# A change to a kernel

A Trainium2 kernel in raw Bass. Each change is traced through the code before it is run; then its result is given, and at the end why.

## The inputs

From the reference program:

~~~python
kernel_name = 'mk_flamingo_gated_d1_seqx_r8_c8f56e'
~~~

The reference program's inputs, by name, type and shape:

~~~text
x: float32 [4, 512, 128]
ctx_1024: float32 [4, 77, 128]
g_xattn: float32 [1]
g_ffn: float32 [1]
L0_xattn_Wq: float32 [128, 128]
L0_xattn_bq: float32 [128]
L0_xattn_Wk: float32 [128, 128]
L0_xattn_bk: float32 [128]
L0_xattn_Wv: float32 [128, 128]
L0_xattn_bv: float32 [128]
L0_xattn_Wo: float32 [128, 128]
L0_xattn_bo: float32 [128]
L0_ffn_Wqkv: float32 [6, 128, 3072]
L0_ffn_q_scale: float32 [6, 64]
L0_ffn_k_scale: float32 [6, 64]
L0_ffn_Wo: float32 [6, 1024, 128]
L0_ffn_ln_g: float32 [6, 128]
L0_ffn_ln_b: float32 [6, 128]
L0_ffn_W1: float32 [6, 128, 682]
L0_ffn_b1: float32 [6, 682]
L0_ffn_W2: float32 [6, 341, 128]
L0_ffn_b2: float32 [6, 128]
~~~

## The kernel

This version passes the check below. Parts that the changes do not touch are left out, as marked.

~~~python
from contextlib import ExitStack
import numpy as np
import concourse.bass as bass
from concourse import mybir
F32 = mybir.dt.float32
BF16 = mybir.dt.bfloat16
ALU = mybir.AluOpType
ACT = mybir.ActivationFunctionType
AX = mybir.AxisListType
P = 128
B, N, C = 4, 512, 128
CTX = 77
DEPTH, HEADS, DH, WIN = 6, 16, 64, 32
INNER = HEADS * DH
DFF = 341
TPG = N // P
GROUPS = DEPTH * B
HALVES = 2
UPG = TPG * HALVES
UNITS = GROUPS * UPG
HU = HEADS // HALVES
HP = HU // 2
UW = HU * DH
NW = P // WIN
BLK = [(0, 128), (128, 128), (256, DFF - 256)]
KO = INNER // P
LN_EPS = 1e-5
NORM_MIN = 1e-12
LN_SHIFT = 2.0 ** 16
SLOTS = UNITS + 22
RINGS = 3
HALF = N // 2
VS = 6
# ... lines 34 to 57 left out
def build(nc, x_in, ctx_in, g_xattn, g_ffn, Wq, bq, Wk, bk, Wv, bv, Wo_x, bo, Wqkv, q_scale, k_scale,
          Wo, ln_g, ln_b, W1, b1, W2, b2, rope_in, mats_in, mask_in, out):
    ctx = ExitStack()
    with ctx:
        def sb(name, shape, dt=F32):
            return ctx.enter_context(nc.sbuf_tensor(name, shape, dt))
        def sem(name):
            return ctx.enter_context(nc.semaphore(name))
        QK = [ctx.enter_context(nc.psum_tensor(f"qk_bank{i}", [P, 2 * UW], F32)) for i in range(2)]
        SC_BANK = ctx.enter_context(nc.psum_tensor("sc_bank", [P, UW], F32))
        RING = [ctx.enter_context(nc.psum_tensor(f"ring_bank{i}", [P, UW], F32)) for i in range(RINGS)]
# ... lines 69 to 77 left out
        wo = sb("wo", [P, 2, KO, C])
        w1 = sb("w1", [P, DFF + len(BLK) * P])
        w2 = sb("w2", [P, len(BLK), C])
        cols = sb("cols", [P, DEPTH, 9])
# ... lines 82 to 112 left out
        def take(start, groups, width):
            return free[:, start:start + groups * width].rearrange("p (a c) -> p a c", c=width)
# ... lines 115 to 142 left out
        w_dma = sem("w_dma")
        w1_dma = sem("w1_dma")
        w2_dma = sem("w2_dma")
        cols_dma = sem("cols_dma")
# ... lines 147 to 221 left out
        def heads(ap, d=DH):
            return ap.rearrange("p (h d) -> p h d", d=d)
        def spread(ap, n):
            return ap.unsqueeze(2).to_broadcast([P, ap.shape[1], n])
        def place(u):
            g, s = u // UPG, u % UPG
            return g, g // B, g % B, s // HALVES, s % HALVES
        def vw_count(u):
            return 16 * sum(2 * NW + (2 if v % UPG >= HALVES else 0) for v in range(u % 2, u + 1, 2))
        turns = {}
        def made(name, i):
            turn = turns[name, i]
            return ring_made[turn % RINGS], turn // RINGS + 1
        def evicted(name, i):
            turn = turns[name, i]
            return ring_read[turn % RINGS], turn // RINGS + 1
        block = ctx.enter_context(nc.Block())
        @block.tensor
        def _(pe):
# ... lines 241 to 308 left out
            def turn(name, i):
                turns[name, i] = len(turns)
                return turns[name, i]
# ... lines 312 to 328 left out
            def values(u):
                if not 0 <= u < UNITS:
                    return
                g, layer, b, t, half = place(u)
                i = turn("v", u)
                cut = 2 * INNER + half * UW
                pe.wait_ge(ring_read[i % RINGS], i // RINGS)
                pe.matmul(RING[i % RINGS][:, :], xT[:, b, t * P:(t + 1) * P], wqkv[:, layer % 2, cut:cut + UW],
                          start=True, stop=True).then_inc(ring_made[i % RINGS], 1)
            def transpose_q(u):
                if not 0 <= u < UNITS:
                    return
                i = turn("q", u)
                pe.wait_ge(ring_read[i % RINGS], i // RINGS)
                pe.wait_ge(q_summed, u + 1)
                for k in range(HP):
                    mm = pe.transpose(RING[i % RINGS][:, k * P:(k + 1) * P], turned[:, u % 2, 0, k * P:(k + 1) * P],
                                      ident[:, :])
                mm.then_inc(ring_made[i % RINGS], 1)
            def transpose_k(u):
                if not 0 <= u < UNITS:
                    return
                i = turn("k", u)
                pe.wait_ge(ring_read[i % RINGS], i // RINGS)
                pe.wait_ge(k_summed, u + 1)
                for k in range(HP):
                    mm = pe.transpose(RING[i % RINGS][:, k * P:(k + 1) * P], turned[:, u % 2, 2, k * P:(k + 1) * P],
                                      ident[:, :])
                mm.then_inc(ring_made[i % RINGS], 1)
            def scores(u):
                if not 0 <= u < UNITS:
                    return
                g, layer, b, t, half = place(u)
                pe.wait_ge(mask_done, u + 1)
                pe.wait_ge(*evicted("q", u))
                for k in range(HP):
                    for w in range(NW):
                        c0 = P * t + WIN * w
                        mm = pe.matmul(heads(SC_BANK[WIN * w:WIN * (w + 1), k * P:(k + 1) * P]),
                                       qT[:, u % 2, k, WIN * w:WIN * (w + 1)],
                                       kB[:, HP * half + k, :, c0:c0 + 2 * WIN], start=False, stop=True,
                                       tile_position=(0, WIN * w), skip_group_check=True)
                mm.then_inc(score_mm, 1)
            def transpose_p(u):
                if not 0 <= u < UNITS:
                    return
                i = turn("p", u)
                pe.wait_ge(ring_read[i % RINGS], i // RINGS)
                pe.wait_ge(exp_done, u + 1)
                for k in range(HP):
                    mm = pe.transpose(RING[i % RINGS][:, k * P:(k + 1) * P], pr[:, u % 2, k * P:(k + 1) * P], ident[:, :])
                mm.then_inc(ring_made[i % RINGS], 1)
            def attend(u):
                if not 0 <= u < UNITS:
                    return
                i = turn("pv", u)
                pe.wait_ge(vw_dma[u % 2], vw_count(u))
                pe.wait_ge(ring_read[i % RINGS], i // RINGS)
                pe.wait_ge(*evicted("p", u))
                for k in range(HP):
                    for w in range(NW):
                        mm = pe.matmul(heads(RING[i % RINGS][WIN * w:WIN * (w + 1), k * P:(k + 1) * P]),
                                       pT[:, u % 2, k, WIN * w:WIN * (w + 1)],
                                       vw[:, u % 2, w, :, k * DH:(k + 1) * DH], start=True, stop=True,
                                       tile_position=(0, WIN * w))
                mm.then_inc(ring_made[i % RINGS], 1)
            def transpose_o(u):
                if not 0 <= u < UNITS:
                    return
                i = turn("o", u)
                pe.wait_ge(ring_read[i % RINGS], i // RINGS)
                pe.wait_ge(*evicted("pv", u))
                for k in range(HP):
                    mm = pe.transpose(RING[i % RINGS][:, k * P:(k + 1) * P], o[:, u % 2, k * P:(k + 1) * P], ident[:, :])
                mm.then_inc(ring_made[i % RINGS], 1)
            def project_out(g, h):
                if not 0 <= g < GROUPS:
                    return
                layer = g // B
                i = turn(f"y{h}", g)
                pe.wait_ge(ring_read[i % RINGS], i // RINGS)
                pe.wait_ge(*evicted("o", UPG * g + UPG // 2 * (h + 1) - 1))
                for k in range(KO):
                    mm = pe.matmul(RING[i % RINGS][:, 0:HALF], wo[:, layer % 2, k, :], oT[:, k, HALF * h:HALF * (h + 1)],
                                   start=(k == 0), stop=(k == KO - 1))
                mm.then_inc(ring_made[i % RINGS], 1)
            def fold_bias(g):
                if not 0 <= g < GROUPS or g % B > 0:
                    return
                layer = g // B
                i = turn("fold", g)
                if g == 0:
                    pe.wait_ge(cols_dma, 16 * 9)
                    pe.wait_ge(w1_pad, 1)
                pe.wait_ge(w1_dma, 16 * (layer + 1))
                pe.wait_ge(ring_read[i % RINGS], i // RINGS)
                for j in range(2):
                    for k in range(3):
                        mm = pe.matmul(RING[i % RINGS][:, 3 * j + k:3 * j + k + 1], w1[:, DFF * j + k * P:DFF * j + (k + 1) * P],
                                       cols[:, layer, 1:2], start=True, stop=True)
                mm.then_inc(ring_made[i % RINGS], 1)
            def mean(g):
                if not 0 <= g < GROUPS:
                    return
                i = turn("mean", g)
                pe.wait_ge(ring_read[i % RINGS], i // RINGS)
                pe.wait_ge(*evicted("y1", g))
                pe.matmul(RING[i % RINGS][:, :], mean_w[:, :], xT[:, g % B, 0:N],
                          start=True, stop=True).then_inc(ring_made[i % RINGS], 1)
            def variance(g):
                if not 0 <= g < GROUPS:
                    return
                i = turn("var", g)
                pe.wait_ge(ring_read[i % RINGS], i // RINGS)
                pe.wait_ge(dsq_done, g + 1)
                pe.matmul(RING[i % RINGS][:, :], mean_w[:, :], dsq[:, :],
                          start=True, stop=True).then_inc(ring_made[i % RINGS], 1)
            def up(name, j, g, k):
                if not 0 <= g < GROUPS:
                    return
                i = turn(f"{name}{k}", g)
                pe.wait_ge(ring_read[i % RINGS], i // RINGS)
                pe.wait_ge(xn_done, g + 1)
                pe.matmul(RING[i % RINGS][:, :], w1[:, DFF * j + k * P:DFF * j + (k + 1) * P], xnT[:, :],
                          start=True, stop=True).then_inc(ring_made[i % RINGS], 1)
            def down(g):
                if not 0 <= g < GROUPS:
                    return
                i = turn("down", g)
                pe.wait_ge(w2_dma, 16 * 2 * (g // B + 1))
                pe.wait_ge(ring_read[i % RINGS], i // RINGS)
                pe.wait_ge(*evicted("a1", g))
                for k, (r, m) in enumerate(BLK):
                    mm = pe.matmul(RING[i % RINGS][:, :], w2[0:m, k, :], uT[0:m, k, :],
                                   start=(k == 0), stop=(k == len(BLK) - 1))
                mm.then_inc(ring_made[i % RINGS], 1)
            def transpose_out(g):
                if not GROUPS - B <= g < GROUPS:
                    return
                i = turn("out", g)
                pe.wait_ge(ring_read[i % RINGS], i // RINGS)
                pe.wait_ge(*evicted("down", g))
                for t in range(TPG):
                    mm = pe.transpose(RING[i % RINGS][:, t * P:(t + 1) * P], xnT[:, t * P:(t + 1) * P], ident[:, :])
                mm.then_inc(ring_made[i % RINGS], 1)
            for n in range(SLOTS):
                g, s = n // UPG, n % UPG
                queries_keys(n)
                attend(n - 5)
                values(n)
                transpose_o(n - 6)
                scores(n - 3)
                transpose_p(n - 4)
                if s == 0:
                    fold_bias(g - 2)
                    mean(g - 2)
                if s == 3:
                    up("gate", 1, g - 2, 0)
                    up("gate", 1, g - 2, 2)
                transpose_k(n - 2)
                if s == 1:
                    variance(g - 2)
                if s == 2:
                    project_out(g - 1, 0)
                if s == 3:
                    up("gate", 1, g - 2, 1)
                    up("a", 0, g - 2, 0)
                if s == 4:
                    up("a", 0, g - 2, 2)
                if s == 5:
                    up("a", 0, g - 2, 1)
                if s == 6:
                    project_out(g - 1, 1)
                if s == 7:
                    down(g - 2)
                if s == 0:
                    transpose_out(g - 3)
                transpose_q(n - 2)
        @block.scalar
        def _(act):
            act.wait_ge(wxT_mm, 1)
            act.activation(wxT[:, :, :].rearrange("p a c -> p (a c)"), ps[0][:, :], ACT.Copy).then_inc(wxT_ev, 1)
            act.wait_ge(ctxT_mm, 1)
            act.activation(ctxT[:, :, :].rearrange("p b s -> p (b s)"), ps[1][:, 0:B * CTX], ACT.Copy).then_inc(ctxT_ev, 1)
            act.wait_ge(small_dma, 16 * 6)
            act.activation(tg[:, :], gcol[:, :], ACT.Tanh).then_inc(tanh_ready, 1)
            act.wait_ge(kx_mm, 1)
            act.activation(kxT[:, :, :].rearrange("p b s -> p (b s)"), ps[2][:, 0:B * CTX], ACT.Identity,
                           bias=bcol[:, 1:2]).then_inc(kx_ev, 1)
            act.wait_ge(vx_mm, 1)
            act.activation(vx[:, :, :].rearrange("p b c -> p (b c)"), ps[3][0:CTX, :], ACT.Copy).then_inc(vx_ev, 1)
            act.wait_ge(cst_ready, 4)
            act.wait_ge(mats_dma, 16 * 2)
            for pair in range(B // 2):
                for j in range(2):
                    act.wait_ge(a_xnT, 2 * pair + j + 1)
                    act.activation(xnT_x[j], ps[4 * j][:, :], ACT.Copy).then_inc(a_xnTev, 1)
                for j in range(2):
                    act.wait_ge(a_q, 2 * pair + j + 1)
                    act.activation(q_x[j], ps[4 * j + 1][:, :], ACT.Identity, bias=bcol[:, 0:1]).then_inc(a_qev, 1)
                for j in range(2):
                    act.wait_ge(a_sub, 2 * pair + j + 1)
                    act.activation(pr_x[j], pr_x[j], ACT.Exp, scale=float(C) ** -0.5).then_inc(a_exp, 1)
                for j in range(2):
                    act.wait_ge(a_pT, 2 * pair + j + 1)
                    act.activation(pT_x[j][0:CTX, :], ps[4 * j + 3][0:CTX, :], ACT.Copy).then_inc(a_pTev, 1)
                for j in range(2):
                    act.wait_ge(a_rT, 2 * pair + j + 1)
                    act.activation(rT_x[j], ps[4 * j + 1][:, :], ACT.Copy).then_inc(a_rTev, 1)
                for j in range(2):
                    b = 2 * pair + j
                    act.wait_ge(b_xT, b + 1)
                    act.activation(xT[0:64, b, 0:N], ps[4 * j + 1][0:64, :], ACT.Copy).then_inc(xT_ready, 1)
                    act.activation(xT[64:C, b, 1:N + 1], ps[4 * j + 1][64:C, :], ACT.Copy).then_inc(xT_ready, 1)
            act.preload_act_table_set("natural_log_exp_and_others")
            act.wait_ge(zero_ready, 2)
            def squares(u):
                if not 0 <= u < UNITS:
                    return
                act.wait_ge(ss_done, u)
                act.wait_ge(qk_mm, u + 1)
                act.activation(sq[:, :], QK[u % 2][:, :], ACT.Square).then_inc(sq_done, 1)
            def copy_v(u):
                if not 0 <= u < UNITS:
                    return
                i = turns["v", u]
                if u >= VS - 2:
                    act.wait_ge(vw_dma[u % 2], vw_count(u - VS + 2))
                act.wait_ge(ring_made[i % RINGS], i // RINGS + 1)
                act.activation(vs[:, u % VS], RING[i % RINGS][:, :].rearrange("p (k h d) -> p h k d", h=2, d=DH),
                               ACT.Copy).then_inc(ring_read[i % RINGS], 1)
            def norm_seed(u):
                if not 0 <= u < UNITS:
                    return
                act.wait_ge(ssm_done, u + 1)
                act.activation(lnn[:, u % 2, :], ssm[:, u % 2, :], ACT.Ln, scale=LN_SHIFT).then_inc(ln_done, 1)
                act.wait_ge(ln_done, u + 1)
                act.activation(seed[:, u % 2, :], lnn[:, u % 2, :], ACT.Exp, bias=shift_back[:, 0:1],
                               scale=-0.5).then_inc(seed_done, 1)
            def copy_qT(u):
                if not 0 <= u < UNITS:
                    return
                i = turns["q", u]
                act.wait_ge(score_mm, past(u - 1))
                act.wait_ge(ring_made[i % RINGS], i // RINGS + 1)
                act.activation(flat(qT[:, u % 2]), RING[i % RINGS][:, :], ACT.Copy).then_inc(ring_read[i % RINGS], 1)
            def copy_kB(u):
                if not 0 <= u < UNITS:
                    return
                g, layer, b, t, half = place(u)
                i = turns["k", u]
                act.wait_ge(ring_made[i % RINGS], i // RINGS + 1)
                for h in range(2):
                    ev = act.activation(kB[64 * h:64 * h + 64, HP * half:HP * half + HP, h, WIN + P * t:WIN + P * t + P],
                                        RING[i % RINGS][64 * h:64 * h + 64, :].rearrange("p (k q) -> p k q", q=P), ACT.Copy)
                ev.then_inc(ring_read[i % RINGS], 1)
            def fill_mask(u):
                if not 0 <= u < UNITS:
                    return
                if u == 0:
                    act.wait_ge(sc_open, 1)
                act.wait_ge(sub_done, u)
                act.activation(heads(SC_BANK[:, :]), mask_f[:, min(u % UPG // HALVES, 1), :].unsqueeze(1).to_broadcast(
                    [P, HU, 2 * WIN]), ACT.Copy).then_inc(mask_done, 1)
            def exponentials(u):
                if not 0 <= u < UNITS:
                    return
                act.wait_ge(sub_done, u + 1)
                act.activation(pr[:, u % 2, :], pr[:, u % 2, :], ACT.Exp).then_inc(exp_done, 1)
            def copy_pT(u):
                if not 0 <= u < UNITS:
                    return
                i = turns["p", u]
                if u >= 2:
                    act.wait_ge(*made("pv", u - 2))
                act.wait_ge(ring_made[i % RINGS], i // RINGS + 1)
                act.activation(flat(pT[:, u % 2]), RING[i % RINGS][:, :], ACT.Copy).then_inc(ring_read[i % RINGS], 1)
            def copy_oT(u):
                if not 0 <= u < UNITS:
                    return
                g, layer, b, t, half = place(u)
                i = turns["o", u]
                if g > 0:
                    act.wait_ge(*made(f"y{t // 2}", g - 1))
                act.wait_ge(ring_made[i % RINGS], i // RINGS + 1)
                act.activation(oT[:, HP * half:HP * half + HP, t * P:(t + 1) * P],
                               RING[i % RINGS][:, :].rearrange("p (k q) -> p k q", q=P),
                               ACT.Copy).then_inc(ring_read[i % RINGS], 1)
            def square_d(g):
                if not 0 <= g < GROUPS:
                    return
                act.wait_ge(*evicted("mean", g))
                act.activation(dsq[:, :], dT[:, :], ACT.Square).then_inc(dsq_done, 1)
            def rstd_seed(g):
                if not 0 <= g < GROUPS:
                    return
                act.wait_ge(*evicted("var", g))
                act.activation(rstd[:, :], dsq[:, :], ACT.Ln).then_inc(f_ln, 1)
                act.wait_ge(f_ln, g + 1)
                act.activation(rstd[:, :], rstd[:, :], ACT.Exp, scale=-0.5).then_inc(f_seeded, 1)
                act.wait_ge(f_seeded, g + 1)
                act.activation(xnT[:, :], rstd[:, :], ACT.Square, scale=0.5 ** 0.5).then_inc(f_half, 1)
            def gelu_table(g):
                if 0 <= g < GROUPS:
                    act.preload_act_table(ACT.Gelu)
            def exp_table(g):
                if 0 <= g < GROUPS:
                    act.preload_act_table_set("natural_log_exp_and_others")
            def gelu(g, k):
                if not 0 <= g < GROUPS:
                    return
                i, m = turns[f"gate{k}", g], BLK[k][1]
                act.wait_ge(*evicted("fold", g - g % B))
                act.wait_ge(ring_made[i % RINGS], i // RINGS + 1)
                act.activation(uT[0:m, k, :], RING[i % RINGS][0:m, :], ACT.Gelu,
                               bias=b1f[0:m, g // B % 2, 3 + k:4 + k]).then_inc(ring_read[i % RINGS], 1)
# ... lines 645 to 669 left out
        def _(dve):
# ... lines 671 to 724 left out
            def sum_squares(u):
                if not 0 <= u < UNITS:
                    return
                dve.wait_ge(sq_done, u + 1)
                dve.tensor_reduce(ss[:, :], heads(sq[:, :]), AX.X, ALU.add).then_inc(ss_done, 1)
            def clamp_squares(u):
                if not 0 <= u < UNITS:
                    return
                dve.wait_ge(ss_done, u + 1)
                dve.tensor_scalar(ssm[:, u % 2, :], ss[:, :], NORM_MIN ** 2, None, ALU.max).then_inc(ssm_done, 1)
            def newton(u):
                if not 0 <= u < UNITS:
                    return
                sd, r = seed[:, u % 2, :], rn[:, u % 2, :]
                dve.wait_ge(seed_done, u + 1)
                dve.scalar_tensor_tensor(out=step[:, :], in0=sd, scalar=-0.5, in1=sd,
                                         op0=ALU.mult, op1=ALU.mult).then_inc(newton_done, 1)
                dve.wait_ge(newton_done, 2 * u + 1)
                dve.tensor_tensor(step[:, :], step[:, :], ssm[:, u % 2, :], ALU.mult).then_inc(newton_done, 1)
                dve.wait_ge(newton_done, 2 * u + 2)
                dve.scalar_tensor_tensor(out=r, in0=step[:, :], scalar=1.5, in1=sd,
                                         op0=ALU.add, op1=ALU.mult).then_inc(rn_done, 1)
            def scale_k(u):
                if not 0 <= u < UNITS:
                    return
                dve.wait_ge(k_turned, past(2 * (u - 1)))
                dve.wait_ge(rn_done, u + 1)
                dve.tensor_tensor(heads(qkn[:, u % 2, UW:]), heads(QK[u % 2][:, UW:]), spread(rn[:, u % 2, HU:], DH),
                                  ALU.mult).then_inc(kn_done, 1)
            def scale_q(u):
                if not 0 <= u < UNITS:
                    return
                dve.wait_ge(q_turned, past(2 * (u - 1)))
                dve.wait_ge(rn_done, u + 1)
                dve.tensor_tensor(heads(qkn[:, u % 2, 0:UW]), heads(QK[u % 2][:, 0:UW]), spread(rn[:, u % 2, 0:HU], DH),
                                  ALU.mult).then_inc(qn_done, 1)
            def maxima(u):
                if not 0 <= u < UNITS:
                    return
                dve.wait_ge(score_mm, u + 1)
                dve.tensor_reduce(mx[:, u % 2, :], heads(SC_BANK[:, :]), AX.X, ALU.max).then_inc(max_done, 1)
            def less_maxima(u):
                if not 0 <= u < UNITS:
                    return
                if u >= 2:
                    dve.wait_ge(*evicted("p", u - 2))
                dve.wait_ge(max_done, u + 1)
                dve.tensor_tensor(heads(pr[:, u % 2, :]), heads(SC_BANK[:, :]), spread(mx[:, u % 2, :], DH),
                                  ALU.subtract).then_inc(sub_done, 1)
            def sum_p(u):
                if not 0 <= u < UNITS:
                    return
                dve.wait_ge(exp_done, u + 1)
                dve.tensor_reduce(rs[:, u % 2, :], heads(pr[:, u % 2, :]), AX.X, ALU.add).then_inc(sum_done, 1)
            def invert_sum(u):
                if not 0 <= u < UNITS:
                    return
                if u >= 2:
                    dve.wait_ge(*evicted("pv", u - 2))
                dve.wait_ge(sum_done, u + 1)
                dve.reciprocal(rr[:, u % 2, :], rs[:, u % 2, :]).then_inc(rec_done, 1)
            def scale_o(u):
                if not 0 <= u < UNITS:
                    return
                if u >= 2:
                    dve.wait_ge(*evicted("o", u - 2))
                i = turns["pv", u]
                dve.wait_ge(rec_done, u + 1)
                dve.wait_ge(ring_made[i % RINGS], i // RINGS + 1)
                dve.tensor_tensor(heads(o[:, u % 2, :]), heads(RING[i % RINGS][:, :]), spread(rr[:, u % 2, :], DH),
                                  ALU.mult).then_inc(ring_read[i % RINGS], 1)
            def add_attention(g, h):
                if not 0 <= g < GROUPS:
                    return
                i = turns[f"y{h}", g]
                low, high = xT[0:64, g % B, HALF * h:HALF * (h + 1)], xT[64:C, g % B, HALF * h + 1:HALF * (h + 1) + 1]
                dve.wait_ge(ring_made[i % RINGS], i // RINGS + 1)
                dve.tensor_tensor(low, low, RING[i % RINGS][0:64, 0:HALF], ALU.add)
                dve.tensor_tensor(high, high, RING[i % RINGS][64:C, 0:HALF], ALU.add).then_inc(ring_read[i % RINGS], 1)
            def add_bias(g):
                if not 0 <= g < GROUPS or g % B > 0:
                    return
                i, layer = turns["fold", g], g // B
                dve.wait_ge(ring_made[i % RINGS], i // RINGS + 1)
                dve.tensor_tensor(b1f[:, layer % 2, :], RING[i % RINGS][:, 0:6], cols[:, layer, 2:8],
                                  ALU.add).then_inc(ring_read[i % RINGS], 1)
            def centre(g):
                if not 0 <= g < GROUPS:
                    return
                i = turns["mean", g]
                dve.wait_ge(ring_made[i % RINGS], i // RINGS + 1)
                dve.tensor_tensor(dT[:, :], RING[i % RINGS][:, :], xT[:, g % B, 0:N],
                                  ALU.subtract).then_inc(ring_read[i % RINGS], 1)
            def add_eps(g):
                if not 0 <= g < GROUPS:
                    return
                i = turns["var", g]
                dve.wait_ge(ring_made[i % RINGS], i // RINGS + 1)
                dve.tensor_scalar(dsq[:, :], RING[i % RINGS][:, :], LN_EPS, None,
                                  ALU.add).then_inc(ring_read[i % RINGS], 1)
            def rstd_newton(g):
                if not 0 <= g < GROUPS:
                    return
                dve.wait_ge(f_half, g + 1)
                dve.tensor_tensor(dsq[:, :], dsq[:, :], xnT[:, :], ALU.mult).then_inc(f_newton, 1)
                dve.wait_ge(f_newton, g + 1)
                dve.scalar_tensor_tensor(out=rstd[:, :], in0=dsq[:, :], scalar=1.5, in1=rstd[:, :],
                                         op0=ALU.subtract, op1=ALU.mult).then_inc(rstd_done, 1)
            def layer_norm(g):
                if not 0 <= g < GROUPS:
                    return
                dve.wait_ge(rstd_done, g + 1)
                dve.scalar_tensor_tensor(out=xnT[:, :], in0=dT[:, :], scalar=cols[:, g // B, 0:1], in1=rstd[:, :],
                                         op0=ALU.mult, op1=ALU.mult).then_inc(xn_done, 1)
            def gated(g, k):
                if not 0 <= g < GROUPS:
                    return
                i, m = turns[f"a{k}", g], BLK[k][1]
                dve.wait_ge(*evicted(f"gate{k}", g))
                dve.wait_ge(ring_made[i % RINGS], i // RINGS + 1)
                dve.scalar_tensor_tensor(out=uT[0:m, k, :], in0=RING[i % RINGS][0:m, :],
                                         scalar=b1f[0:m, g // B % 2, k:k + 1], in1=uT[0:m, k, :],
                                         op0=ALU.add, op1=ALU.mult).then_inc(ring_read[i % RINGS], 1)
            def add_ffn(g):
                if not 0 <= g < GROUPS:
                    return
                i, layer = turns["down", g], g // B
                low, high = xT[0:64, g % B, 0:N], xT[64:C, g % B, 1:N + 1]
                to = (xnT[0:64, :], xnT[64:C, :]) if layer == DEPTH - 1 else (low, high)
                dve.wait_ge(ring_made[i % RINGS], i // RINGS + 1)
                dve.scalar_tensor_tensor(out=to[0], in0=RING[i % RINGS][0:64, :], scalar=cols[0:64, layer, 8:9], in1=low,
                                         op0=ALU.add, op1=ALU.add)
                dve.scalar_tensor_tensor(out=to[1], in0=RING[i % RINGS][64:C, :], scalar=cols[64:C, layer, 8:9], in1=high,
                                         op0=ALU.add, op1=ALU.add).then_inc(ring_read[i % RINGS], 1)
            def finish(g):
                if not GROUPS - B <= g < GROUPS:
                    return
                i, b = turns["out", g], g % B
                rows = x1[:, TPG * b:TPG * (b + 1), :].rearrange("p t c -> p (t c)")
                dve.wait_ge(ring_made[i % RINGS], i // RINGS + 1)
                dve.scalar_tensor_tensor(out=rows, in0=RING[i % RINGS][:, :], scalar=tg[:, 1:2], in1=rows,
                                         op0=ALU.mult, op1=ALU.add).then_inc(ring_read[i % RINGS], 1)
            for n in range(SLOTS):
                g, s = n // UPG, n % UPG
                sum_p(n - 5)
                newton(n - 2)
                scale_k(n - 2)
                maxima(n - 4)
                invert_sum(n - 5)
                less_maxima(n - 4)
                if s == 1:
                    add_bias(g - 2)
                    centre(g - 2)
                if s == 2:
                    add_eps(g - 2)
                if s == 5:
                    gated(g - 2, 2)
                if s == 6:
                    gated(g - 2, 1)
                sum_squares(n - 1)
                if s == 0:
                    add_ffn(g - 3)
                clamp_squares(n - 1)
                if s == 3:
                    add_attention(g - 1, 0)
                    rstd_newton(g - 2)
                if s == 7:
                    add_attention(g - 1, 1)
                scale_q(n - 2)
                scale_o(n - 5)
                if s == 3:
                    layer_norm(g - 2)
                if s == 4:
                    gated(g - 2, 0)
                if s == 1:
                    finish(g - 3)
        @block.gpsimd
        def _(pool):
            pool.memset(cols[:, :, :], 0.0).then_inc(zero_ready, 1)
            pool.memset(w1[:, 2 * DFF:], 0.0).then_inc(w1_pad, 1)
            pool.memset(kB[:, :, :, :], 0.0).then_inc(zero_ready, 1)
            pool.wait_ge(cst_ready, 3)
            for pair in range(B // 2):
                for stat, rst in ((a_stat, a_rstd), (b_stat, b_rstd)):
                    for j in range(2):
                        b = 2 * pair + j
                        pool.wait_ge(stat, 2 * TPG * b + 2 * TPG)
                        pool.tensor_scalar(vare_x[j], mv_x[j][:, :, 1], LN_EPS, None, ALU.add).then_inc(rst, 1)
                        pool.wait_ge(rst, 2 * b + 1)
                        pool.tensor_tensor(rstd_x[j], vare_x[j], minus_half[:, 0:TPG], ALU.pow).then_inc(rst, 1)
            pool.wait_ge(cst_dma, 16)
            pool.wait_ge(scale_dma, 16 * 6)
            for t in range(TPG):
                pool.tensor_tensor(tables[:, 0, t, :], rope[:, t, :], scales[:, 0, :], ALU.mult).then_inc(table_ready, 1)
            pool.wait_ge(b_xT, B)
            pool.memset(free, 0.0).then_inc(vw_zero, 1)
            halves = lambda ap: ap.rearrange("p (h a d) -> p h a d", a=2, d=DH // 2)
            def turn_by_cos(u, i):
                g, layer, b, t, half = place(u)
                table = tables[:, layer % 2, t, 2 * DH * i:2 * DH * i + DH]
                return pool.tensor_tensor(heads(turned[:, u % 2, 2 * i, :]), heads(qkn[:, u % 2, i * UW:(i + 1) * UW]),
                                          table.unsqueeze(1).to_broadcast([P, HU, DH]), ALU.mult)
            def turn_by_sin(u, i):
                g, layer, b, t, half = place(u)
                table = tables[:, layer % 2, t, 2 * DH * i + DH:2 * DH * (i + 1)]
                return pool.tensor_tensor(
                    halves(turned[:, u % 2, 2 * i + 1, :]), halves(qkn[:, u % 2, i * UW:(i + 1) * UW])[:, :, ::-1, :],
                    table.rearrange("p (a d) -> p a d", a=2).unsqueeze(1).to_broadcast([P, HU, 2, DH // 2]), ALU.mult)
            def turn_q(u):
                if not 0 <= u < UNITS:
                    return
                if u >= 2:
                    pool.wait_ge(*evicted("q", u - 2))
                pool.wait_ge(qn_done, u + 1)
                turn_by_cos(u, 0).then_inc(q_turned, 1)
                turn_by_sin(u, 0).then_inc(q_turned, 1)
            def turn_k(u):
                if not 0 <= u < UNITS:
                    return
                if u >= 2:
                    pool.wait_ge(*evicted("k", u - 2))
                if u % (UPG * B) == 0:
                    pool.wait_ge(table_ready, TPG * (u // (UPG * B) + 1))
                pool.wait_ge(kn_done, u + 1)
                turn_by_cos(u, 1).then_inc(k_turned, 1)
                turn_by_sin(u, 1).then_inc(k_turned, 1)
            def sum_q(u):
                if not 0 <= u < UNITS:
                    return
                pool.wait_ge(q_turned, 2 * u + 2)
                q = turned[:, u % 2, 0, :]
                pool.tensor_tensor(q, q, turned[:, u % 2, 1, :], ALU.add).then_inc(q_summed, 1)
            def sum_k(u):
                if not 0 <= u < UNITS:
                    return
                pool.wait_ge(k_turned, 2 * u + 2)
                k = turned[:, u % 2, 2, :]
                pool.tensor_tensor(k, k, turned[:, u % 2, 3, :], ALU.add).then_inc(k_summed, 1)
            def next_table(g):
                if not 0 <= g < GROUPS - B:
                    return
                layer, part = g // B + 1, g % B
                if part == 0:
                    pool.wait_ge(scale_dma, 16 * 6 * (g // B + 2))
                pool.tensor_tensor(tables[:, (g // B + 1) % 2, part, :], rope[:, part, :], scales[:, layer % 2, :],
                                   ALU.mult).then_inc(table_ready, 1)
            for n in range(SLOTS):
                g, s = n // UPG, n % UPG
                turn_k(n)
                sum_k(n)
                turn_q(n)
                sum_q(n)
                if s == 4:
                    next_table(g)
        @block.sync
        def _(sp):
            xt = x_in.rearrange("b (t p) c -> p (b t) c", p=P)
            half = B * TPG // 2
            sp.dma_start(x1[:, 0:half, :], xt[:, 0:half, :]).then_inc(x_dma[0], 16)
            sp.dma_start(ident[:, :], mats_in).then_inc(mats_dma, 16)
            sp.dma_start(mask_f[:, :, :], mask_in).then_inc(mats_dma, 16)
            sp.dma_start(ctx_sb[:, :, :], ctx_in.rearrange("b s c -> s b c")).then_inc(wx_dma, 16)
            for i, w in enumerate((Wq, Wk, Wv, Wo_x)):
                sp.dma_start(wx_in[:, i, :], w).then_inc(wx_dma, 16)
            sp.dma_start(bcol[:, 0:1], bq.unsqueeze(1)).then_inc(small_dma, 16)
            sp.dma_start(bcol[:, 1:2], bk.unsqueeze(1)).then_inc(small_dma, 16)
            sp.dma_start(brow[:, 0, :], bv.unsqueeze(0)).then_inc(small_dma, 16)
            sp.dma_start(brow[:, 1, :], bo.unsqueeze(0)).then_inc(small_dma, 16)
            sp.dma_start(gcol[:, 0:1], g_xattn.unsqueeze(0).to_broadcast([P, 1])).then_inc(small_dma, 16)
            sp.dma_start(gcol[:, 1:2], g_ffn.unsqueeze(0).to_broadcast([P, 1])).then_inc(small_dma, 16)
            sp.dma_start(x1[:, half:, :], xt[:, half:, :]).then_inc(x_dma[1], 16)
            sp.dma_start(rope[:, :, :], rope_in).then_inc(cst_dma, 16)
            def layer_scales(layer):
                h = DH // 2
                for i, s in enumerate((q_scale, k_scale)):
                    for dst, src in ((0, 0), (DH, h), (DH + h, 0)):
                        n = DH if dst == 0 else h
                        sp.dma_start(scales[:, layer % 2, 2 * DH * i + dst:2 * DH * i + dst + n],
                                     s[layer:layer + 1, src:src + n].to_broadcast([P, n])).then_inc(scale_dma, 16)
            layer_scales(0)
            sp.dma_start(wqkv[:, 0, :], Wqkv[0]).then_inc(w_dma, 16)
            sp.dma_start(wo[:, 0, :, :], Wo[0].rearrange("(k p) n -> p k n", p=P)).then_inc(w_dma, 16)
            sp.dma_start(w1[:, 0:2 * DFF], W1[0]).then_inc(w1_dma, 16)
            def second_weights(layer):
                sp.dma_start(w2[:, 0:2, :], W2[layer, 0:2 * P, :].rearrange("(i p) n -> p i n", p=P)).then_inc(w2_dma, 16)
                sp.dma_start(w2[0:DFF - 2 * P, 2, :], W2[layer, 2 * P:DFF, :]).then_inc(w2_dma, 16)
            second_weights(0)
            sp.wait_ge(zero_ready, 1)
            with nc.allow_non_contiguous_dma(reason="a few bias columns"):
                sp.dma_start(cols[:, :, 0], ln_g.rearrange("l p -> p l")).then_inc(cols_dma, 16)
                sp.dma_start(cols[:, :, 1], ln_b.rearrange("l p -> p l")).then_inc(cols_dma, 16)
                sp.dma_start(cols[:, :, 8], b2.rearrange("l p -> p l")).then_inc(cols_dma, 16)
                for half in range(2):
                    for i, (r, m) in enumerate(BLK):
                        sp.dma_start(cols[0:m, :, 2 + 3 * half + i],
                                     b1[:, DFF * half + r:DFF * half + r + m].rearrange("l p -> p l")
                                     ).then_inc(cols_dma, 16)
            def v_copies(u):
                if not 0 <= u < UNITS:
                    return
                k, s = u % 2, u % UPG
                src = vs[:, u % VS]
                rows = lambda ap: ap.rearrange("p a d -> p (a d)")
                if u == 0:
                    sp.wait_ge(vw_zero, 1)
                sp.wait_ge(*evicted("v", u))
                if u >= 2:
                    sp.wait_ge(*made("pv", u - 2))
                for h in range(2):
                    for w in range(NW):
                        if w > 0:
                            sp.dma_start(vw[64 * h:64 * h + 64, k, w, h, :],
                                         rows(src[WIN * (w - 1):WIN * (w + 1), h])).then_inc(vw_dma[k], 16)
                            continue
                        sp.dma_start(vw[64 * h + WIN:64 * h + 64, k, w, h, :],
                                     rows(src[0:WIN, h])).then_inc(vw_dma[k], 16)
                        if s >= HALVES:
                            sp.dma_start(vw[64 * h:64 * h + WIN, k, w, h, :],
                                         rows(vs[P - WIN:P, (u - 2) % VS, h])).then_inc(vw_dma[k], 16)
            def next_projections(g):
                if not 0 <= g < GROUPS - B:
                    return
                q = INNER * 3 // 4
                layer, part = g // B + 1, g % B
                if layer > 1:
                    sp.wait_ge(*evicted("y1", B * (layer - 1) - 1))
                sp.dma_start(wqkv[:, layer % 2, part * q:(part + 1) * q],
                             Wqkv[layer, :, part * q:(part + 1) * q]).then_inc(w_dma, 16)
                sp.dma_start(wo[:, layer % 2, 2 * part:2 * part + 2, :],
                             Wo[layer, 2 * P * part:2 * P * (part + 1), :].rearrange("(k p) n -> p k n", p=P)
                             ).then_inc(w_dma, 16)
            def next_ffn(g):
                if not 0 <= g < GROUPS - B or g % B != B - 1:
                    return
                layer = g // B + 1
                sp.wait_ge(*evicted("a1", g))
                sp.dma_start(w1[:, 0:2 * DFF], W1[layer]).then_inc(w1_dma, 16)
                sp.wait_ge(*evicted("down", g))
                second_weights(layer)
            for n in range(SLOTS):
                g, s = n // UPG, n % UPG
                if s == 0 and g % B == 0 and g < GROUPS - B:
                    sp.wait_ge(table_ready, TPG * (g // B + 1))
                    layer_scales(g // B + 1)
                v_copies(n - 3)
                if s == (7 if g % B == 0 else 2):
                    next_projections(g)
                if s == 0:
                    next_ffn(g - 3)
            ot = out.rearrange("b (t p) c -> p (b t) c", p=P)
            for b in range(B):
                sp.wait_ge(*evicted("out", GROUPS - B + b))
                sp.dma_start(ot[:, TPG * b:TPG * (b + 1), :], x1[:, TPG * b:TPG * (b + 1), :]).then_inc(out_dma, 16)
            sp.wait_ge(out_dma, 16 * B)
_INS = ["x", "ctx_1024", "g_xattn", "g_ffn", "L0_xattn_Wq", "L0_xattn_bq", "L0_xattn_Wk", "L0_xattn_bk", "L0_xattn_Wv",
        "L0_xattn_bv", "L0_xattn_Wo", "L0_xattn_bo", "L0_ffn_Wqkv", "L0_ffn_q_scale", "L0_ffn_k_scale", "L0_ffn_Wo",
        "L0_ffn_ln_g", "L0_ffn_ln_b", "L0_ffn_W1", "L0_ffn_b1", "L0_ffn_W2", "L0_ffn_b2"]
def kernel(**inputs):
    import numpy as _np
    import concourse.bacc as _bacc
    from concourse import mybir as _mybir
    from concourse.bass_utils import run_bass_kernel_spmd as _run
    nc = _bacc.Bacc("TRN2", target_bir_lowering=False, num_devices=1)
    arrays, args = {}, []
    given = [(n, _np.ascontiguousarray(inputs[n])) for n in _INS]
    given += list(zip(("rope", "mats", "mask"), constants()))
    for name, a in given:
        arrays[f"in_{name}_dram"] = a
        args.append(nc.dram_tensor(f"in_{name}_dram", a.shape, _mybir.dt.from_np(a.dtype), kind="ExternalInput").ap())
    out = nc.dram_tensor("out_0_dram", (B, N, C), _mybir.dt.float32, kind="ExternalOutput").ap()
    build(nc, *args, out)
    r = _run(nc, [arrays], core_ids=[0])
    return r.results[0]["out_0_dram"]
~~~

## The check

Each version is built for the chip and then run in the instruction-level simulator with its race detector on. The run must end, and the outputs must be finite and agree with the reference within bounds. A version can fail by a data race, a semaphore race, a deadlock, NaN or inf, wrong values, a read of memory that it has not written, or a refusal by the build. The simulator fills memory that was never written with NaN and refuses most reads of bytes that still belong to an earlier tile.

## Change 1, to the kernel above

~~~diff
--- before.py
+++ after.py
@@ -480,8 +480,9 @@
                 scores(n - 3)
                 transpose_p(n - 4)
                 if s == 0:
+                    mean(g - 2)
+                if s == 2:
                     fold_bias(g - 2)
-                    mean(g - 2)
                 if s == 3:
                     up("gate", 1, g - 2, 0)
                     up("gate", 1, g - 2, 2)
@@ -869,14 +870,15 @@
                 sum_p(n - 5)
                 newton(n - 2)
                 scale_k(n - 2)
+                scale_q(n - 2)
                 maxima(n - 4)
                 invert_sum(n - 5)
                 less_maxima(n - 4)
                 if s == 1:
-                    add_bias(g - 2)
                     centre(g - 2)
                 if s == 2:
                     add_eps(g - 2)
+                    add_bias(g - 2)
                 if s == 5:
                     gated(g - 2, 2)
                 if s == 6:
@@ -890,7 +892,6 @@
                     rstd_newton(g - 2)
                 if s == 7:
                     add_attention(g - 1, 1)
-                scale_q(n - 2)
                 scale_o(n - 5)
                 if s == 3:
                     layer_norm(g - 2)
@@ -1053,14 +1054,16 @@
                 sp.dma_start(wo[:, layer % 2, 2 * part:2 * part + 2, :],
                              Wo[layer, 2 * P * part:2 * P * (part + 1), :].rearrange("(k p) n -> p k n", p=P)
                              ).then_inc(w_dma, 16)
-            def next_ffn(g):
+            def next_up(g):
                 if not 0 <= g < GROUPS - B or g % B != B - 1:
                     return
-                layer = g // B + 1
                 sp.wait_ge(*evicted("a1", g))
-                sp.dma_start(w1[:, 0:2 * DFF], W1[layer]).then_inc(w1_dma, 16)
+                sp.dma_start(w1[:, 0:2 * DFF], W1[g // B + 1]).then_inc(w1_dma, 16)
+            def next_down(g):
+                if not 0 <= g < GROUPS - B or g % B != B - 1:
+                    return
                 sp.wait_ge(*evicted("down", g))
-                second_weights(layer)
+                second_weights(g // B + 1)
             for n in range(SLOTS):
                 g, s = n // UPG, n % UPG
                 if s == 0 and g % B == 0 and g < GROUPS - B:
@@ -1069,8 +1072,10 @@
                 v_copies(n - 3)
                 if s == (7 if g % B == 0 else 2):
                     next_projections(g)
+                if s == 6:
+                    next_up(g - 2)
                 if s == 0:
-                    next_ffn(g - 3)
+                    next_down(g - 3)
             ot = out.rearrange("b (t p) c -> p (b t) c", p=P)
             for b in range(B):
                 sp.wait_ge(*evicted("out", GROUPS - B + b))
~~~

### Trace

1. The diff, hunk by hunk.
   - PE slot loop: `fold_bias(g - 2)` moves from `s == 0` to `s == 2`, after `transpose_p(n - 4)`. It touches one RING bank, `w1`, `cols`, and the order of `turns`.
   - DVE: `scale_q(n - 2)` goes up, right after `scale_k(n - 2)`. It touches `qkn`, `QK`, `rn`, `qn_done`.
   - DVE: `add_bias(g - 2)` moves from `s == 1` to `s == 2`, after `add_eps`. It touches `b1f` and `ring_read`. The old late `scale_q` is removed.
   - SP: `next_ffn` is split into `next_up` and `next_down`, with the same waits and DMAs.
   - SP: `next_up(g - 2)` runs at `s == 6`, `next_down(g - 3)` at `s == 0`.

2. The ring order after the first hunk. Each PE function that uses a RING bank takes `i = turn(...)`, so PE trace order fixes banks as `i % 3`. In a slot with `s == 2`, call the turn of `attend(n - 5)` T. Then come `values(n)` at T+1, `transpose_o(n - 6)` at T+2, `scores` with no turn, `transpose_p(n - 4)` at T+3, `fold_bias` at T+4, `transpose_k(n - 2)` at T+5, `project_out(g - 1, 0)` at T+6 and `transpose_q` at T+7. `queries_keys` is partly left out, but it stands before `attend`, so it cannot alter these differences. The `turns` keys are unchanged, so `made` and `evicted` find their names and compute their values from the new order.

3. The first real trip of `fold_bias`. It returns when `g - 2 < 0` or `(g - 2) % B > 0`, so the first call that works has loop g = 2, s = 2, n = 18. The units there are pv 13, v 18, o 12, p 14, fold 0, k 16, y0 1, q 16. All lie between 0 and UNITS - 1 = 191, so none of the calls returns early. The waits of `fold_bias` on `cols_dma`, `w1_pad` and `w1_dma >= 16` rest on start-up DMAs and memsets that do not depend on this slot.

4. What does `transpose_p(14)` need at n = 18? It quotes `pe.wait_ge(ring_read[i % RINGS], i // RINGS)` with i = T+3. Its bank is that of T, and the count asked for includes the read of turn T. Turn T is `("pv", 13)`. Its reader is `scale_o(13)`, whose `tensor_tensor` does `.then_inc(ring_read[i % RINGS], 1)`. Each earlier turn of the bank yields one increment, so nothing else can supply that count: the next user of the bank is `transpose_p` itself.

5. Where does DVE issue `scale_o(13)`? It is called as `scale_o(n - 5)` at n = 18, near the end of the slot. Before it in the same slot stand `sum_p(13)`, `newton(16)`, `scale_k(16)`, `scale_q(16)`, `maxima(14)`, `invert_sum(13)`, `less_maxima(14)`, `add_eps(0)` and now `add_bias(0)`. The last one starts with `dve.wait_ge(ring_made[i % RINGS], i // RINGS + 1)` for i = T+4. The increment that meets it comes from the last matmul of `fold_bias(0)`. Bank (T+4) % 3 is that of T+1; the increment of `values(18)` brings it only to the value one below the one asked for.

6. Can PE reach `fold_bias(0)` without `scale_o(13)`? PE has one instruction stream, and `transpose_p(14)` stands before `fold_bias(0)` in it. Its wait from step 4 stops the stream. So PE waits for `scale_o(13)` on DVE; DVE waits at `add_bias(0)` for `fold_bias(0)` on PE. The Trainium skill (Architecture, the big picture) describes each engine as having its own instruction stream and program counter, meeting others only at semaphores; its TensorE page calls the VectorE queue strict FIFO. No path lets `scale_o` pass a waiting `add_bias`. The cycle closes and does not depend on timing.

7. Is the cycle new, or does a similar one exist for neighbours? The other DVE ring readers use results of the slot before: `centre` at s == 1 reads `mean` from s == 0, `add_eps` at 2 reads `variance` from 1, `add_attention` at 3 reads `project_out` from 2, `gated` 0, 2, 1 at 4, 5, 6 read `up` from 3, 4, 5, and `add_ffn` at 0 reads `down` from 7. Before the change `add_bias` at 1 read `fold` from 0, when PE needed nothing from DVE slot 1. Only the moved pair now sits in the same slot, with its read ahead of `scale_o`.

8. Does the early `scale_q` stop or race sooner? It waits on `q_turned >= past(2 * (u - 1))`, which covers `turn_q(u - 1)` on Pool, the reader of the other half of `qkn`, and on `rn_done >= u + 1`. At n = 18, u = 16, Pool needs `evicted("q", 13)` for `turn_q(15)`; that transpose was issued at slot 15. The `rn_done` increment comes from `newton(16)`, just before. `past` is in the lines left out. The QK bank and `rn` are guarded by the same waits as for `scale_k`. This closes.

9. The SP split. `next_up(g - 2)` at s == 6 waits `evicted("a1", g)`, first for group 3 at n = 46, where DVE runs `gated(3, 1)` in its own slot 46. `v_copies(43)` stands ahead of that wait, so the copies due in the slot are issued. The write of `w1[:, 0:2 * DFF]` follows the eviction of a1, the last `up` of the group in PE order. The next `fold_bias` waits `w1_dma >= 32`. `next_down` keeps its wait on `down`. No overlap is found, and n = 46 lies after the stop at n = 18.

10. Data before n = 18. `add_bias` and `fold_bias` return for every earlier slot, and `gelu` of group 0 waits for the fold eviction, so it cannot read `b1f` early. Nothing earlier among the printed lines goes wrong.

11. Weighing. The cycle of steps 4 to 6 holds on every schedule and is met at slot 18, the first fold. No race or value fault comes ahead of it. The forecast is that PE stands at `transpose_p(14)` and DVE at `add_bias(0)`, and the other engines then run out of work behind them: a deadlock.

Verdict before the run: it deadlocks (chance of passing: 3 in 100).

### Result

The version deadlocked.

~~~text
DeadlockException: Deadlock detected!
simulate(): machine quiescent with 13 timeline(s) still parked — deadlock:
  Core 0: ACT waits for DVE, DVE waits for PE, PE waits for ACT.
  Core 0: ACT is stuck at I-14673 (Activation, kernel.py:565): ssm_done (Sem164) is 17 and must be >= 18. DVE I-20381 (TensorScalarPtr, kernel.py:735) would add 1, but comes 2 instructions after I-20377, where DVE is stuck; 174 more instructions would add to it.
  Core 0: DVE is stuck at I-20377 (TensorTensor, kernel.py:810): ring_made1 (Sem156) is 32 and must be >= 33. PE I-1276 (Matmult, kernel.py:427) would add 1, but comes 12 instructions after I-1262, where PE is stuck; 442 more instructions would add to it.
  Core
~~~

## Trying a fix

Steps 5 to 7 found it: DVE's `ring_made1`, 32 of 33, awaits `fold_bias`. ACT's `ssm_done`, 17 of 18, awaits the later `clamp_squares`, a second tie. PE's line is cut. `add_bias` must follow slot 18's `scale_o`; slot 19 keeps the late fold.

~~~diff
--- before.py
+++ after.py
@@ -879,4 +879,5 @@
                 if s == 2:
                     add_eps(g - 2)
+                if s == 3:
                     add_bias(g - 2)
                 if s == 5:
~~~

At slot 19 `add_bias` stands behind `clamp_squares(17)` and `scale_o(13)`. The fold's bank is next used by `transpose_q(16)`, three turns later, the distance it had before the change. `gelu` loses nothing, since `transpose_p(15)` holds back the first gate product until `scale_o(14)`. The risks are ACT's left-out slot order and a fault behind the early `scale_q` or the split weight loads; the copied spacing outweighs them. Chance of passing: 88 in 100.

The patched version passed the check.

The run confirms that reading the fold one slot later removes the deadlock in the simulator; the patched version was not run on a chip. The patch cures the fault and gives up only the same-slot read. "`add_bias` must follow slot 18's `scale_o`" rests on the fold's place: a fold three or more turns after `attend(13)` cannot issue before that read. The early `scale_q` and the split loads passed together with it; neither was tested alone.

## Why change 1 failed

The deciding rule, from the skill's architecture page and its TensorE page on queues, is that each engine has its own stream, VectorE is strict FIFO and TensorE's matmuls keep program order; the code supplies the waits. The original kernel was protected by folding at `s == 0` and reading at `s == 1`. A chip would hang too, though none was run.

The trace in hindsight. Steps 4 to 6 decided it, by a real PE and DVE cycle. The message names a longer one through ACT, which the trace missed. Step 4 passes over the `exp_done` wait of `transpose_p(14)`, which ACT's `exponentials(14)` meets; PE's line is cut and ACT's slot order is left out, so PE's link to ACT is not shown. Step 5's list of what stands before `scale_o(13)` is incomplete: `sum_squares(17)` and `clamp_squares(17)` stand between `add_bias(0)` and it, and ACT waits for the second. Step 11's "run out of work behind them" does not show ACT as a link of the reported cycle.

Step 7: "The other DVE ring readers use results of the slot before" is false: `scale_o(n - 5)` reads `attend(n - 5)` of the same slot, so "Only the moved pair now sits in the same slot" fails too, though the moved pair is the only one of them whose read stands ahead of `scale_o`.

Step 8: "covers `turn_q(u - 1)` on Pool, the reader of the other half" is false if the unseen `past` keeps its argument: for u = 16 the count 30 covers units 0 to 14, and unit 14 used the same half.

The ring numbers hold: T = 93, fold 97. The patched version keeps the early `scale_q` and the SP split and passes, so neither brought a fault that the check could see there.

To carry over. When a producer or its consumer is moved within the stream of an in-order engine, list every wait at or ahead of the producer, through third engines as well, and check that none needs an instruction queued behind the consumer.
